# Rescheduling the Vector engine's kept-tile bias, fill bookkeeping and second-layer statistics in the attention loop

A Trainium2 kernel in raw Bass, reviewed for correctness before it was run.

## The reference

~~~python
import numpy as np
import jax
import jax.numpy as jnp
def _softmax(x, axis=-1):
    return jax.nn.softmax(x, axis=axis)
def _gelu(x):
    return jax.nn.gelu(x, approximate=True)
def _silu(x):
    return jax.nn.silu(x)
def _sigmoid(x):
    return jax.nn.sigmoid(x)
def _layernorm(x, axis=-1, eps=1e-5):
    m = jnp.mean(x, axis=axis, keepdims=True)
    v = jnp.var(x, axis=axis, keepdims=True)
    return (x - m) / jnp.sqrt(v + eps)
def _scatter_add(tgt, idx, src, axis=0):
    return tgt.at[idx].add(src)
def _segment_sum(src, seg, n):
    return jax.ops.segment_sum(src, seg, n)
kernel_name = 'mk_conv_preact_d2_conv_nchw256_75f7cd'
def setup_inputs(seed: int = 0):
    np.random.seed(seed)
    _w = jnp.asarray
    def _rec_inputs():
        import jax
        import jax.numpy as jnp
        _gk = jax.random.key(seed)
        x = -0.0002928 + 1 * jax.random.normal(jax.random.fold_in(_gk, 1), (4, 256, 64, 64), jnp.float32)
        return x
    x = _rec_inputs()
    def _L0_conv_setup():
        import jax, jax.numpy as jnp
        import numpy as np
        C = 256
        CK = C // 8
        key = jax.random.key(seed)
        ks = jax.random.split(key, 7)
        sc = 0.05
        x = jax.random.normal(ks[0], (4, C, 64, 64), dtype=jnp.float32)
        Wq = jax.random.normal(ks[1], (CK, C), dtype=jnp.float32) * sc
        bq = jax.random.normal(ks[2], (CK,), dtype=jnp.float32) * sc
        Wk = jax.random.normal(ks[3], (CK, C), dtype=jnp.float32) * sc
        bk = jax.random.normal(ks[4], (CK,), dtype=jnp.float32) * sc
        Wv = jax.random.normal(ks[5], (C, C), dtype=jnp.float32) * sc
        bv = jax.random.normal(ks[6], (C,), dtype=jnp.float32) * sc
        gamma = jnp.array([0.5], dtype=jnp.float32)
        return {'x': x, 'Wq': Wq, 'bq': bq, 'Wk': Wk, 'bk': bk, 'Wv': Wv, 'bv': bv, 'gamma': gamma}
    _L0_conv_all = _L0_conv_setup()
    _L0_conv_in = {k: v for k, v in _L0_conv_all.items() if k in ('Wq', 'bq', 'Wk', 'bk', 'Wv', 'bv', 'gamma', )}
    del _L0_conv_all
    def _L1_conv_setup():
        import jax, jax.numpy as jnp
        import numpy as np
        C_MID = 32
        _ROWS = np.concatenate([np.arange(C_MID - i) + i for i in range(C_MID)])
        _COLS = np.concatenate([np.arange(C_MID - i) for i in range(C_MID)])
        def _bn_relu(y, g, b, m, v, eps=1e-05):
            inv = g / jnp.sqrt(v + eps)
            return jax.nn.relu(y * inv[:, None, None] + (b - m * inv)[:, None, None])
        key = jax.random.key(seed)
        ks = jax.random.split(key, 14)
        B, Cin, H, W = (16, 256, 64, 64)
        mid, T, Cout = (C_MID, C_MID * (C_MID + 1) // 2, 256)
        return {'x': jax.random.normal(ks[0], (B, Cin, H, W), jnp.float32), 'w1': jax.random.normal(ks[1], (mid, Cin), jnp.float32) * 0.05, 'b1': jax.random.normal(ks[2], (mid,), jnp.float32) * 0.05, 'g1': jax.random.uniform(ks[3], (mid,), jnp.float32, 0.5, 1.5), 'be1': jax.random.normal(ks[4], (mid,), jnp.float32) * 0.1, 'm1': jax.random.normal(ks[5], (mid,), jnp.float32) * 0.1, 'v1': jax.random.uniform(ks[6], (mid,), jnp.float32, 0.5, 1.5), 'w2': jax.random.normal(ks[7], (Cout, T), jnp.float32) * 0.05, 'b2': jax.random.normal(ks[8], (Cout,), jnp.float32) * 0.05, 'g2': jax.random.uniform(ks[9], (Cout,), jnp.float32, 0.5, 1.5), 'be2': jax.random.normal(ks[10], (Cout,), jnp.float32) * 0.1, 'm2': jax.random.normal(ks[11], (Cout,), jnp.float32) * 0.1, 'v2': jax.random.uniform(ks[12], (Cout,), jnp.float32, 0.5, 1.5)}
    _L1_conv_all = _L1_conv_setup()
    _L1_conv_in = {k: v for k, v in _L1_conv_all.items() if k in ('w1', 'b1', 'g1', 'be1', 'm1', 'v1', 'w2', 'b2', 'g2', 'be2', 'm2', 'v2', )}
    del _L1_conv_all
    return {
        "x": x,
        "L0_conv_Wq": _L0_conv_in["Wq"],
        "L0_conv_bq": _L0_conv_in["bq"],
        "L0_conv_Wk": _L0_conv_in["Wk"],
        "L0_conv_bk": _L0_conv_in["bk"],
        "L0_conv_Wv": _L0_conv_in["Wv"],
        "L0_conv_bv": _L0_conv_in["bv"],
        "L0_conv_gamma": _L0_conv_in["gamma"],
        "L1_conv_w1": _L1_conv_in["w1"],
        "L1_conv_b1": _L1_conv_in["b1"],
        "L1_conv_g1": _L1_conv_in["g1"],
        "L1_conv_be1": _L1_conv_in["be1"],
        "L1_conv_m1": _L1_conv_in["m1"],
        "L1_conv_v1": _L1_conv_in["v1"],
        "L1_conv_w2": _L1_conv_in["w2"],
        "L1_conv_b2": _L1_conv_in["b2"],
        "L1_conv_g2": _L1_conv_in["g2"],
        "L1_conv_be2": _L1_conv_in["be2"],
        "L1_conv_m2": _L1_conv_in["m2"],
        "L1_conv_v2": _L1_conv_in["v2"],
    }
def reference(x, L0_conv_Wq, L0_conv_bq, L0_conv_Wk, L0_conv_bk, L0_conv_Wv, L0_conv_bv, L0_conv_gamma, L1_conv_w1, L1_conv_b1, L1_conv_g1, L1_conv_be1, L1_conv_m1, L1_conv_v1, L1_conv_w2, L1_conv_b2, L1_conv_g2, L1_conv_be2, L1_conv_m2, L1_conv_v2):
    import jax
    import jax.numpy as jnp
    def _L0_conv_ref(x, Wq, bq, Wk, bk, Wv, bv, gamma):
        import jax, jax.numpy as jnp
        import numpy as np
        C = 256
        CK = C // 8
        B, Cc, H, W = x.shape
        xf = x.reshape(B, Cc, H * W)
        f = jnp.einsum('kc,bcn->bkn', Wq, xf) + bq[None, :, None]
        g = jnp.einsum('kc,bcn->bkn', Wk, xf) + bk[None, :, None]
        h = jnp.einsum('oc,bcn->bon', Wv, xf) + bv[None, :, None]
        s = jnp.einsum('bki,bkj->bij', f, g)
        beta = jax.nn.softmax(s, axis=1)
        o = jnp.einsum('bci,bij->bcj', h, beta)
        o = gamma[0] * o
        return o.reshape(B, Cc, H, W)
    def _L1_conv_ref(x, w1, b1, g1, be1, m1, v1, w2, b2, g2, be2, m2, v2):
        import jax, jax.numpy as jnp
        import numpy as np
        C_MID = 32
        _ROWS = np.concatenate([np.arange(C_MID - i) + i for i in range(C_MID)])
        _COLS = np.concatenate([np.arange(C_MID - i) for i in range(C_MID)])
        def _bn_relu(y, g, b, m, v, eps=1e-05):
            inv = g / jnp.sqrt(v + eps)
            return jax.nn.relu(y * inv[:, None, None] + (b - m * inv)[:, None, None])
        y = jnp.einsum('bchw,oc->bohw', x, w1) + b1[:, None, None]
        y = _bn_relu(y, g1, be1, m1, v1)
        yb = jnp.transpose(y, (0, 2, 3, 1))
        rows = jnp.asarray(_ROWS)
        cols = jnp.asarray(_COLS)
        packed = yb[..., rows] * yb[..., cols]
        z = jnp.einsum('bhwt,ot->bohw', packed, w2) + b2[:, None, None]
        return _bn_relu(z, g2, be2, m2, v2)
    def _gn(v, G=32, eps=1e-5):
        B_, C_, H_, W_ = v.shape
        g = v.reshape(B_, G, C_ // G, H_, W_)
        m = jnp.mean(g, axis=(2, 3, 4), keepdims=True)
        s = jnp.var(g, axis=(2, 3, 4), keepdims=True)
        return ((g - m) / jnp.sqrt(s + eps)).reshape(v.shape)
    def _ln_c(v, eps=1e-6):
        m = jnp.mean(v, axis=1, keepdims=True)
        s = jnp.var(v, axis=1, keepdims=True)
        return (v - m) / jnp.sqrt(s + eps)
    def _ln_t(v, eps=1e-5):
        m = jnp.mean(v, axis=-1, keepdims=True)
        s = jnp.var(v, axis=-1, keepdims=True)
        return (v - m) / jnp.sqrt(s + eps)
    def _to_tokens(v):
        B_, C_, H_, W_ = v.shape
        return v.reshape(B_, C_, H_ * W_).transpose(0, 2, 1)
    def _from_tokens(t, like):
        B_, C_, H_, W_ = like.shape
        return t.transpose(0, 2, 1).reshape(B_, C_, H_, W_)
    x = x + _L0_conv_ref(_gn(x), L0_conv_Wq, L0_conv_bq, L0_conv_Wk, L0_conv_bk, L0_conv_Wv, L0_conv_bv, L0_conv_gamma)
    x = x + _L1_conv_ref(_gn(x), L1_conv_w1, L1_conv_b1, L1_conv_g1, L1_conv_be1, L1_conv_m1, L1_conv_v1, L1_conv_w2, L1_conv_b2, L1_conv_g2, L1_conv_be2, L1_conv_m2, L1_conv_v2)
    return x
_drawn_inputs = setup_inputs
def setup_inputs(seed=0):
    import zlib
    import numpy as np
    out = dict(_drawn_inputs(seed))
    spreads = {}
    factors = {}
    for name, (base, spread) in spreads.items():
        noise = np.random.default_rng([zlib.crc32(name.encode()), seed]).standard_normal(out[name].shape)
        drawn = base * np.exp(spread * noise) if base else spread * noise
        out[name] = jnp.asarray(drawn.astype(out[name].dtype))
    for name, factor in factors.items():
        out[name] = (out[name] * factor).astype(out[name].dtype)
    return out
~~~

## The kernel before

This version passed the check below.

Parts that the change does not touch are left out, as marked.

~~~python
from contextlib import ExitStack
import concourse.bass as bass
from concourse import mybir
B, C, HW = 4, 256, 4096
CK = C // 8
MID = 32
PAIRS = MID * (MID + 1) // 2
P = 128
CH = 512
NCH = HW // CH
NT = HW // P
QT = CH // P
H2 = C // P
GROUP = 8
REM = PAIRS - 4 * P
W2C = 4 * P + 96
GN_EPS = 1e-5
BN_EPS = 1e-5
GN_MAX = 182.0
TINY = 1e-30
F16_TOP = 2.0 ** 15
QK_TOP = 2.0 ** 14
M_ROWS = (2.0 ** 14, 2.0 ** 3, 2.0 ** -6)
KEPT_FROM = 2
TURNS_OF = (1, 2, 3, 4, 5, 0, 6, 7)
LO = 2.0 ** 11
EXP_SHIFT = 8.0
SLOTS = 3
LEAD = 5
GRING = 10
RING = 4
STEPS = NCH * NT
TURNS = MID // 2
V_BQ, V_BK, V_BV, V_GAMMA, V_B1, V_G1, V_BE1, V_M1, V_V1 = 0, 1, 2, 4, 5, 6, 7, 8, 9
V_B2, V_G2, V_BE2, V_M2, V_V2, V_FROW, V_LOW, V_N = 10, 12, 14, 16, 18, 20, 21, 22
def build(nc, x, wq, wk, wv, w1, w2, vec, ident, gmean, sel, out):
    f32, f16 = mybir.dt.float32, mybir.dt.float16
    ACT = mybir.ActivationFunctionType
    ALU = mybir.AluOpType
    AX = mybir.AxisListType.X
    ctx = ExitStack()
    with ctx:
        def sb(name, shape, dt):
            return ctx.enter_context(nc.sbuf_tensor(name, shape, dt))
        def sem(name):
            return ctx.enter_context(nc.semaphore(name))
# ... lines 47 to 87 left out
        turned = nc.dram_tensor("turned", (2, 2 * MID, CH), f32)
# ... lines 89 to 125 left out
        acc = [ctx.enter_context(nc.psum_tensor(f"acc{i}", [P, CH], f32)) for i in range(QT)]
        sps = [ctx.enter_context(nc.psum_tensor(f"sps{i}", [P, CH], f32)) for i in range(2)]
        tps = [ctx.enter_context(nc.psum_tensor(f"tps{i}", [P, CH], f32)) for i in range(2)]
# ... lines 129 to 146 left out
        t_mm = [sem("t_mm0"), sem("t_mm1")]
        t_free = [sem("t_free0"), sem("t_free1")]
        nm_ok = sem("nm_ok")
        m_pool = sem("m_pool")
# ... lines 151 to 181 left out
        NLOADS = 5
        LASTB = B - 1
        SHARED = NCH * LASTB
# ... lines 185 to 189 left out
        VORD = (6, 0, 1, 2, 3, 4, 5, 7)
        NORMED = ((0, 1), (3,), (2,), (5,), (4,), (7,), (6,), ())
        JOBS = [("first", 0, c) for c in range(NCH)]
# ... lines 193 to 203 left out
        JOB = {job: i for i, job in enumerate(JOBS)}
# ... lines 205 to 211 left out
        LAST_THERE = {job: next((j for j in JOBS[:i][::-1] if slot_of(j) == slot_of(job)), None)
                      for i, job in enumerate(JOBS)}
        SHARED_OUT = [("second", LASTB, c) for c in range(2, NCH)]
        BY_ACT = [("first", 0, c) for c in range(2, NCH)]
        BY_DVE = {job: sum(j not in BY_ACT for j in JOBS[:i + 1]) for i, job in enumerate(JOBS)}
        THROUGH = []
# ... lines 218 to 221 left out
        VISIT = {use: i for i, use in enumerate(THROUGH)}
# ... lines 223 to 230 left out
        def before(n):
            if n < SHARED:
                return n - 1 if 0 < n < SHARED - 1 else None
            return n - 2
        def y_made(n):
# ... lines 236 to 256 left out
        ORDER = (("x", 0), ("x", 1), ("x", 2), ("qk", 0), ("x", 3), ("v", 0, 0), ("v", 0, 1), ("max", 2), ("qk", 1),
# ... lines 258 to 263 left out
        EARLY = [(t, c) for c in range(NCH) for t in range(QT)] + [(QT, c) for c in range(NCH)]
        AHEAD = len(EARLY)
        ALL = B * NT * NCH
        FIRST_TILE = KEPT_FROM * QT
        TILES = B * NT
        kept_fill = {}
        def kept(u):
            return u // NT >= KEPT_FROM and u % NCH == 4
# ... lines 272 to 281 left out
        MADE = [u for u in range(B * STEPS) if not kept(u)]
        def step_of(v):
            return MADE[v]
        def tile_at(u, place):
            tile = (u + AHEAD - place) // NCH
            return tile if (u + AHEAD - place) % NCH == 0 and FIRST_TILE <= tile < TILES else None
        def tile_before(u, place):
            return tile_at(u - NCH, place)
        def half_of(job):
            return JOB[job] % 2 if job[0] == "first" else 0
# ... lines 292 to 302 left out
        STATS = {0: (8, 11, 15), 1: (11, 15, 21), 2: (11, 18)}
        @block.sync
        def _(sp):
# ... lines 306 to 354 left out
            def turn(tile):
                if tile < FIRST_TILE or tile >= TILES:
                    return
                sp.wait_ge(kl_ok, tile - FIRST_TILE + 1)
                G = tile // QT - 2
# ... lines 360 to 433 left out
        def _(dve):
            V = nc.vector
# ... lines 436 to 460 left out
            def magnitude(o, v, least, step=s):
                step(V.scalar_tensor_tensor(o, v, -1.0, v, ALU.mult, ALU.max))
                step(V.tensor_scalar(o, o, least, None, ALU.add))
            def moments(layer, n):
                if layer == 0 and n:
# ... lines 466 to 474 left out
                V.tensor_tensor(gin[layer][:, :, 1], bag[layer][:, :, 1], gmq[layer][:], ALU.add).then_inc(gn_in, 1)
            filled = [0, 0]
            def full(par):
                filled[par] += 1
                dve.wait_ge(t_mm[par], filled[par])
            def variance(layer, par):
                gs, gq, gv = gsb[layer], gmq[layer], gve[layer]
                full(par)
                V.tensor_copy(gs[:].rearrange("p h k -> p (h k)"), tps[par][:, 0:4]).then_inc(t_free[par], 1)
                dve.wait_ge(t_free[par], filled[par])
                g(V.tensor_tensor(gq[:], gs[:, :, 0], gs[:, :, 0], ALU.mult))
                g(V.tensor_tensor(gv[:], gs[:, :, 1], gq[:], ALU.subtract))
# ... lines 487 to 501 left out
            dve.wait_ge(set_pe, 1)
            s(V.tensor_scalar(esc[:], tps[1][:, 0:1], GN_MAX ** 2 / QK_TOP ** 2, None, ALU.mult))
            over_stats(V.reciprocal(col(K_C2), esc[:]))
            over_stats(V.reciprocal(col(K_BB), col(K_NQ)))
# ... lines 506 to 511 left out
            over_stats(V.tensor_tensor(col(K_BB), col(K_T), col(K_C2), ALU.mult))
            over_stats(V.tensor_scalar(wqn, wqn, col(K_A), None, ALU.mult))
            keys = slice(2 * CK, 4 * CK)
            over_stats(V.tensor_scalar(wqn[keys, :], wkn[keys, :], sc[keys, K_BB:K_BB + 1], None, ALU.mult))
            mark["scaled_qk"] = s.n
            over_stats(V.tensor_scalar(col(K_RV, 2), col(K_RV, 2), TINY, GN_MAX / F16_TOP, ALU.add, ALU.mult))
# ... lines 518 to 526 left out
            over_stats(V.tensor_scalar(mw[:, 6], mw[:, 0], 0.0, col(K_C2), ALU.mult, ALU.add))
            over_stats(V.tensor_scalar(mw[:, 6], mw[:, 6], EXP_SHIFT, None, ALU.mult))
            while counted[0] < H2 * NCH:
                first_stats()
# ... lines 531 to 541 left out
            def second_weights():
                dve.wait_ge(w1_in, 32)
                s(V.tensor_scalar(col(K_W), vc(V_V1), BN_EPS, None, ALU.add))
                yield
                s(V.tensor_scalar(col(K_W + 1, 2), vc(V_V2, 2), BN_EPS, None, ALU.add))
                mark["variances"] = s.n
                yield
# ... lines 549 to 555 left out
                for h in range(H2):
                    s(V.tensor_scalar(w2n[:, h], w2n[:, h], col(K_U + h), None, ALU.mult))
                    yield
                s(V.tensor_reduce(col(K_RS1), w1n, AX, ALU.add, apply_absolute_value=True))
# ... lines 560 to 567 left out
                yield
                s(V.tensor_scalar(w1n, w1n, col(K_U), None, ALU.mult))
                mark["scaled"] = s.n
                yield
                s(V.tensor_tensor(col(K_T1), vc(V_B1), vc(V_M1), ALU.subtract))
                s(V.scalar_tensor_tensor(col(K_T1), col(K_T1), col(K_INV1), vc(V_BE1), ALU.mult, ALU.add))
                yield
                magnitude(col(K_T), col(K_YB), 0.0)
                yield
                dve.wait_ge(set_act, 3)
                V.tensor_tensor(w1T[:, 1], tps[1][:, 0:256].rearrange("p (h c) -> p h c", h=2), w1T[:, 0], ALU.subtract)
                s(V.tensor_tensor(w2r[32:64, :], tps[1][32:64, C:2 * C], w2r[32:64, :], ALU.subtract))
                mark["part0"] = s.n
                yield
                s(V.tensor_scalar(col(K_YB), col(K_T), GN_MAX, None, ALU.mult))
                yield
                magnitude(col(K_U), col(K_T1), 1e-15)
                yield
                dve.wait_ge(set_act, 4)
                s(V.tensor_tensor(w2T[:, 1, 0:2], tps[1][:].rearrange("p (g c) -> p g c", g=2), w2T[:, 0, 0:2],
                                  ALU.subtract))
                mark["part1"] = s.n
                yield
                s(V.tensor_tensor(col(K_YB), col(K_YB), col(K_U), ALU.add))
                yield
                s(V.tensor_tensor(col(K_YB), col(K_YB), col(K_YB), ALU.mult))
                mark["squares"] = s.n
                yield
                dve.wait_ge(set_act, 5)
                s(V.tensor_tensor(w2T[:, 1, 2:4], tps[1][:].rearrange("p (g c) -> p g c", g=2), w2T[:, 0, 2:4],
                                  ALU.subtract))
                mark["weights"] = s.n
                yield
                s(V.tensor_tensor(col(K_INV2, 2), vc(V_G2, 2), col(K_W + 1, 2), ALU.mult))
                s(V.tensor_tensor(t2[:], vc(V_B2, 2), vc(V_M2, 2), ALU.subtract))
                yield
                s(V.tensor_tensor(t2[:], t2[:], col(K_INV2, 2), ALU.mult))
                s(V.tensor_tensor(t2[:], t2[:], vc(V_BE2, 2), ALU.add))
                yield
                s(V.tensor_tensor(col(K_INV2, 2), col(K_INV2, 2), col(K_MX, 2), ALU.mult))
                dve.wait_ge(set_pe, 7)
                s(V.tensor_scalar(col(K_T), tps[1][:, 8:9], 1.0 / F16_TOP, None, ALU.mult))
                mark["read"] = s.n
                s(V.reciprocal(col(K_A2), col(K_T)))
                mark["square"] = s.n
                yield
                dve.wait_ge(set_pool, 4)
                s(V.tensor_scalar(col(K_AA), col(K_AA), LO ** 0.5, None, ALU.mult))
                yield
                s(V.tensor_tensor(col(K_T), col(K_AA), col(K_AA), ALU.mult))
                s(V.reciprocal(col(K_IA), col(K_T)))
                yield
                s(V.tensor_scalar(sc2[:], col(K_INV2, 2), col(K_IA), LO, ALU.mult, ALU.mult))
                s(V.tensor_tensor(col(K_T), col(K_INV1), col(K_RS1), ALU.mult))
                yield
                s(V.tensor_tensor(s1a[:], col(K_T), col(K_AA), ALU.mult))
                s(V.tensor_tensor(t1a[:], col(K_T1), col(K_AA), ALU.mult))
                mark["scales"] = s.n
                yield
            SECOND = [(0, t) for t in (13, 14, 17, 19, 20, 23, 25, 27, 28)]
            SECOND += [(1, t) for t in (10, 13, 14, 17, 18, 19, 20, 21, 22, 23, 25, 27)]
            SECOND += [(2, t) for t in (10, 13, 14, 16)] + [(J, 11) for J in (3, 4, 5, 6)]
            def normed(job):
                kind, b, c = job
                layer, k = int(kind == "second"), JOB[job]
                if kind == "first" or kind != "second" and job not in VISIT:
                    dve.wait_ge(x_in[b % 2][c], 16 * (b // 2 + 1))
                if job in VISIT:
                    dve.wait_ge(xt_in, 16 * (VISIT[job] + 1))
                if k >= 2:
                    dve.wait_ge(xl_ok, kept_until(job))
                for h in range(1 if job in SHARED_OUT else H2):
                    src = xt[:, h] if job in VISIT else xb[b % 2][:, h, c * CH:(c + 1) * CH]
                    last = V.tensor_scalar(xn[half_of(job)][:, h], src, rstd[layer][:, h:h + 1], nbias[layer][:, h:h + 1],
                                           ALU.mult, ALU.add)
                last.then_inc(xn_ok, 1)
            def qk_low(b, c, bank):
                par = qk_set(b, c)
                dve.wait_ge(qk_hi, qk_made(b, c))
                if b or c >= 2:
                    dve.wait_ge(fg_in[par], spreads(b, c - 2) if c >= 2 else spreads(b - 1, NCH - 2))
                V.scalar_tensor_tensor(qkl[par], bank[:], (bqk2 if b else bqk)[:], qkh[par], ALU.add,
                                       ALU.subtract).then_inc(qk_lo, 1)
            def value_low(b, f, t, bank):
                dve.wait_ge(h_hi, 2 * b * NCH + f + 1)
                V.tensor_tensor(htl[:, t:t + 2], bank[:].rearrange("p (t c) -> p t c", t=2), hth[:, t:t + 2, 0:C],
                                ALU.subtract).then_inc(h_lo, 1)
            def piece_max(tile, c, par):
                full(par)
                V.reduce_max(mx[:, tile, c:c + 1], tps[par][:], AX).then_inc(t_free[par], 1)
            def step_piece(u):
                if u + AHEAD < ALL:
                    tile, place = divmod(u + AHEAD, NCH)
                    if place != 5 or tile < FIRST_TILE:
                        piece_max(tile % NT, TURNS_OF[place], 0)
            def kept_max(tile):
                filled[0] += 1
                kept_fill[tile] = filled[0]
                dve.wait_ge(t_free[0], filled[0])
                V.reduce_max(mx[:, tile % NT, 0:1], ks[:], AX).then_inc(kx_ok, 1)
            def kept_bias(tile):
                dve.wait_ge(kx_ok, tile - FIRST_TILE + 1)
                dve.wait_ge(t_free[0], filled[0])
                V.tensor_reduce(kn[:], mx[:, tile % NT], AX, ALU.max, negate=True).then_inc(kn_ok, 1)
                dve.wait_ge(kn_ok, tile - FIRST_TILE + 1)
                V.tensor_scalar(kbias[:], kn[:], mw[:, 6, 0:1], esc[:], ALU.add, ALU.mult).then_inc(kbias_ok, 1)
            def tile_max(G):
                if G:
                    dve.wait_ge(m_rows, G)
                for par in range(2):
                    dve.wait_ge(t_free[par], filled[par])
                if G >= KEPT_FROM:
                    dve.wait_ge(kx_ok, QT * (G - KEPT_FROM + 1))
                carry_wait()
                t = G % NCH * QT
                V.tensor_reduce(nm[:], mx[:, t:t + QT], AX, ALU.max, negate=True).then_inc(nm_ok, 1)
            def low_part(u):
                v = made(u)
                dve.wait_ge(p32_ok, v + 1)
                V.tensor_tensor(pl[:, v % SLOTS], p32[:, v % SLOTS], ph[:, v % SLOTS],
                                ALU.subtract).then_inc(pl_ok, 1)
            def divide(G, some):
                for j in some:
                    if j + 1 < QT:
                        dve.wait_ge(acc_mm, G * (QT - 1) + j + 1)
                    else:
                        dve.wait_ge(p_free, (G + 1) * NT)
                    V.reciprocal(rinv[:, j:j + 1], acc[j][:, C:C + 1]).then_inc(rinv_ok, 1)
                    if j >= 2:
                        dve.wait_ge(rinv_ok, G * QT + j + 1)
                        V.tensor_scalar(ot[:, j], acc[j][:, 0:C], rinv[:, j:j + 1], None,
                                        ALU.mult).then_inc(ot_dve, 1)
            def finish(G, h, par):
                b, J = divmod(G, NCH)
                full(par)
                dve.wait_ge(bv_ok, G + 1)
                at = slice(J * CH, (J + 1) * CH)
                V.scalar_tensor_tensor(xb[b % 2][:, h, at], tps[par][:], vout[:, h:h + 1], xb[b % 2][:, h, at],
                                       ALU.mult, ALU.add).then_inc(t_free[par], 1)
            def second_stats(G, h, par):
                b, J = divmod(G, NCH)
                dve.wait_ge(t_free[par], filled[par])
                ins = V.bn_stats(bst[1][:, h, J], xb[b % 2][:, h, J * CH:(J + 1) * CH])
                if J == NCH - 1 and h == H2 - 1:
                    ins.then_inc(st_ok[1], 1)
            def next_stats(b, c, h):
                use = ("stats", b, c)
                if h == 0:
                    if use in VISIT:
                        dve.wait_ge(xt_in, 16 * (VISIT[use] + 1))
                    else:
                        dve.wait_ge(x_in[b % 2][c], 16)
                src = xt[:, h] if use in VISIT else xb[b % 2][:, h, c * CH:(c + 1) * CH]
                ins = V.bn_stats(bst[0][:, h, c], src)
                if h == H2 - 1:
                    ins.then_inc(xt_free, 1)
            def product(n, grp):
                rows = rows_of(grp)
                dve.wait_ge(sel_mm, 5 * (n - SHARED) + grp + 1)
                V.tensor_tensor(product_at(n, grp), yb[set_of(n)][0:rows, :], product_at(n, grp),
                                ALU.mult).then_inc(pb_dve, 1)
            def product_low(n, grp):
                k = halves_set(n)
                dve.wait_ge(qh_ok, 5 * n + grp + 1)
                if grp < 4:
                    if grp == 0 and before(n) is not None:
                        dve.wait_ge(z_mm, 2 * (before(n) + 1))
                    V.scalar_tensor_tensor(ql[k][:, grp], qh[k][:, grp], -LO, product_at(n, grp), ALU.mult,
                                           ALU.add).then_inc(ql_ok, 1)
                else:
                    V.scalar_tensor_tensor(qh[k][64:96, 4], qh[k][64:96, 4], -LO, product_at(n, 4)[64:96, :],
                                           ALU.mult,
                                           ALU.add).then_inc(ql_ok, 1)
            def project():
                early = iter([(t, c, i % 2) for i, (t, c) in enumerate(EARLY)])
                made = 0
                for part in ORDER:
                    if part[0] == "x" and ("first", 0, part[1]) not in BY_ACT:
                        normed(("first", 0, part[1]))
                    if part == ("x", 1):
                        s(V.tensor_scalar(vout[:], col(K_RV, 2), vc(V_GAMMA), None, ALU.mult))
                        s(V.tensor_scalar(gbv[:], vc(V_BV, 2), vc(V_GAMMA), None, ALU.mult))
                        mark["gbv"] = s.n
                        s(V.tensor_copy(idh[:], idn[:]))
                        mark["half"] = s.n
                    if part[0] == "qk":
                        qk_low(0, part[1], sps[part[1] % 2])
                    if part[0] == "v":
                        c, k = part[1:]
                        value_low(0, 2 * c + k, c * QT + 2 * k, h_bank(c, k))
                    if part[0] == "max":
                        for _ in range(part[1]):
                            piece_max(*next(early))
                            made += 1
                            if made == QT * NCH:
                                tile_max(0)
            def values(b):
                G = b * NCH
                step_piece(G * NT - 1)
                if tile_at(G * NT - 1, NCH - 1) is not None:
                    kept_bias(tile_at(G * NT - 1, NCH - 1))
                divide(G - 1, range(QT))
                for f in range(2 * NCH):
                    value_low(b, f, VORD[f // 2] * QT + f % 2 * 2, value_bank(f))
                    if f in (1, 3, 5, 7):
                        normed(("v", b, VORD[RING + f // 2]))
                    if f == 2:
                        finish(G - 1, 0, 1)
                    if f == 4:
                        finish(G - 1, 1, 1)
                    if f in (5, 6):
                        second_stats(G - 1, f - 5, 1)
                    if f == 9:
                        moments(1, b - 1)
                    if f == 11:
                        low_part(G * NT)
                    if f == 13:
                        variance(1, 1)
                    if f == 15:
                        bias(second_norm(b - 1), 1)
            def attend(b):
                if b == 0:
                    low_part(0)
                for J in range(NCH):
                    G = b * NCH + J
                    n = (b - 1) * NCH + J
                    nxt = b < LASTB and 3 <= J <= 6
                    for t in range(NT):
                        u = G * NT + t
                        if t == 0 and J:
                            divide(G - 1, (0,))
                        if u and (t or J):
                            step_piece(u - 1)
                        if t == 24 and G + 1 < B * NCH:
                            tile_max(G + 1)
                        if t == 0 and J:
                            divide(G - 1, range(1, QT))
                        if (t + 1 < NT or J + 1 < NCH) and not kept(u + 1):
                            low_part(u + 1)
                        if (t or J) and tile_at(u - 1, NCH - 1) is not None:
                            kept_bias(tile_at(u - 1, NCH - 1))
                        if tile_at(u - 1, 5) is not None:
                            kept_max(tile_at(u - 1, 5))
                        if b == 0 and (J, t) in SECOND:
                            next(weights)
                        if b and n >= 1 and t in (3, 4, 7, 10, 12):
                            product_low(n - 1, (3, 4, 7, 10, 12).index(t))
                        if J and t in (5, 8):
                            finish(G - 1, (t - 5) // 3, 1)
                        if J and t in (6, 9):
                            second_stats(G - 1, (t - 6) // 3, 1)
                        if b and t in (13, 18)[:len(NORMED[J])]:
                            if J == 0 and t == 13:
                                dve.wait_ge(gn_ok, second_norm(b - 1) + 1)
                            normed(("second", b - 1, NORMED[J][(13, 18).index(t)]))
                        if nxt and t == 15:
                            normed(("qk", b + 1, 2 * (J - 3) + 1))
                        if nxt and t == 23:
                            qk_low(b + 1, 2 * (J - 3), tps[1])
                        if b < LASTB and J in STATS:
                            for i, at in enumerate(STATS[J]):
                                if t in (at, at + 1):
                                    next_stats(b + 1, 3 * J + i, t - at)
                        if b < LASTB and J == 2:
                            if t == 20:
                                moments(0, b + 1)
                            if t == 22:
                                variance(0, 1)
                            if t == 25:
                                bias(first_norm(b + 1), 0)
                            if t == 27:
                                dve.wait_ge(gn_ok, first_norm(b + 1) + 1)
                        if b < LASTB and 2 <= J <= 5 and t == 27:
                            normed(("qk", b + 1, 2 * (J - 2)))
                        if b < LASTB and J == NCH - 1 and t in (13, 16, 19, 22):
                            normed(("v", b + 1, VORD[(13, 16, 19, 22).index(t)]))
            project()
            weights = second_weights()
            attend(0)
            for b in range(1, B):
                values(b)
                attend(b)
            LG = B * NCH - 1
            divide(LG, range(QT))
            for h in range(H2):
                finish(LG, h, h)
            for h in range(H2):
                second_stats(LG, h, h)
            moments(1, LASTB)
            product_low(SHARED - 1, 0)
            variance(1, 0)
            for grp in range(1, 3):
                product_low(SHARED - 1, grp)
            bias(second_norm(LASTB), 1)
            dve.wait_ge(gn_ok, second_norm(LASTB) + 1)
            normed(("second", LASTB, 0))
            for grp in range(3, 5):
                product_low(SHARED - 1, grp)
            normed(("second", LASTB, 1))
            k = set_of(SHARED)
            dve.wait_ge(yh_ok, 1)
            V.tensor_tensor(yst[k], yb[k], yst[k], ALU.subtract).then_inc(yl_ok, 1)
            product(SHARED, 0)
            product(SHARED, 1)
            product_low(SHARED, 0)
            normed(("second", LASTB, 2))
            for grp in range(2, 5):
                product(SHARED, grp)
                product_low(SHARED, grp - 1)
            product_low(SHARED, 4)
            for c in range(NCH - 1):
                n = SHARED + c
                product(n + 1, 0)
                if c + 3 < NCH:
                    normed(("second", LASTB, c + 3))
                for grp in range(1, 5):
                    product(n + 1, grp)
                    product_low(n + 1, grp - 1)
                product_low(n + 1, 4)
            dve.wait_ge(z_ok, 2 * B * NCH)
            o = z_half(B * NCH - 1, 1)
            V.tensor_tensor(o, o, xb[LASTB % 2][:, 1, HW - CH:HW], ALU.add).then_inc(res_dve, 1)
        @block.gpsimd
        def _(pool):
            tt = nc.gpsimd.tensor_tensor
            nc.gpsimd.memset(exps[:, 0:3], -0.5)
            nc.gpsimd.memset(exps[:, 3:4], 0.5)
            nc.gpsimd.memset(mrow[:], 0.0)
            nc.gpsimd.memset(hth[:, :, C:C + 1], 1.0)
            for i in range(3):
                nc.gpsimd.memset(mw[:, i], M_ROWS[i])
                nc.gpsimd.memset(mw[:, 3 + i], 1 / M_ROWS[i])
            nc.gpsimd.memset(ones, 1.0).then_inc(set_pool, 1)
            pool.wait_ge(set_pool, 1)
            pool.wait_ge(set_dve, mark["ratio"])
            tt(sc[:, K_A:K_A + 1], sc[:, K_T:K_T + 1], exps[:, 3:4], ALU.pow).then_inc(set_pool, 1)
            def power(k, layer):
                pool.wait_ge(gn_var, k + 1)
                tt(rstd[layer][:], gve[layer][:], exps[:, 0:2], ALU.pow).then_inc(gn_pow, 1)
            def halves_low(n):
                k = set_of(n)
# ... lines 909 to 936 left out
            def kept_low(tile):
                if tile < FIRST_TILE or tile >= TILES:
                    return
                pool.wait_ge(kp_ok, tile - FIRST_TILE + 1)
# ... lines 941 to 1026 left out
        def _(act):
            A = nc.scalar.activation
# ... lines 1029 to 1049 left out
            def high(job):
                kind, b, c = job
                layer, k = int(kind == "second"), JOB[job]
                if c == 0:
                    act.wait_ge(gn_ok, (second_norm(b) if layer else first_norm(b)) + 1)
                if kind == "first" or kind != "second" and job not in VISIT:
                    act.wait_ge(x_in[b % 2][c], 16 * (b // 2 + 1))
                if job in VISIT:
# ... lines 1058 to 1083 left out
            def qk_high(b, c, bank):
                par = qk_set(b, c)
                act.wait_ge(qk_mm, qk_made(b, c))
                if b or c >= 2:
                    act.wait_ge(fg_in[par], spreads(b, c - 2) if c >= 2 else spreads(b - 1, NCH - 2))
                A(qkh[par], bank[:], ACT.Identity, bias=(bqk2 if b else bqk)[:]).then_inc(qk_hi, 1)
# ... lines 1090 to 1102 left out
            def keep(tile):
                act.wait_ge(t_mm[0], kept_fill[tile])
                if tile > FIRST_TILE:
                    act.wait_ge(kl_ok, tile - FIRST_TILE)
                A(ks[:], tps[0][:], ACT.Copy).then_inc(t_free[0], 1)
            def kept_powers(tile):
                act.wait_ge(kbias_ok, tile - FIRST_TILE + 1)
# ... lines 1110 to 1127 left out
            def product_high(n, grp):
# ... lines 1129 to 1131 left out
                else:
                    act.wait_ge(pb_dve, 5 * (n - SHARED) + grp + 1)
                if grp == 0 and before(n) is not None:
                    act.wait_ge(z_mm, 2 * (before(n) + 1))
                if n == SHARED - 1 and grp == 0:
# ... lines 1137 to 1156 left out
            def values(b):
                G = b * NCH
# ... lines 1159 to 1169 left out
            def attend(b):
                for J in range(NCH):
                    G, n = b * NCH + J, (b - 1) * NCH + J
                    nxt = b < LASTB and 3 <= J <= 6
                    for t in range(NT):
                        u = G * NT + t
                        if (b == 0 or J or t > 1) and not kept(u):
                            powers(u)
                        if tile_at(u - 2, 5) is not None:
                            keep(tile_at(u - 2, 5))
                        if tile_before(u, 4) is not None:
                            kept_powers(tile_before(u, 4))
                        if b == 0 and (J, t) in ((1, 20), (1, 23), (2, 11)):
# ... lines 1183 to 1254 left out
        def _(pe):
# ... lines 1256 to 1272 left out
            def free(par):
                if freed[par]:
                    pe.wait_ge(t_free[par], freed[par])
            def fill(ins, par):
                freed[par] += 1
# ... lines 1278 to 1283 left out
            def queries_keys(job, bank):
# ... lines 1285 to 1287 left out
                for i in range(H2):
                    for w, v in ((0, xh), (0, xl), (1, xh)):
                        last = mm(bank[:], wqkT[:, w, i], v[:, slot_of(job), i], start=(i == 0 and w == 0 and v is xh),
                                  stop=(i == H2 - 1 and w == 1))
                last.then_inc(qk_mm, 1)
            def queries_keys_two(b, c, bank):
                slots = [slot_of(("qk", b, c + e)) for e in range(2)]
                pe.wait_ge(xl_ok, JOB["qk", b, c + 1] + 1)
                for i in range(H2):
                    for w, v in ((0, xh), (0, xl), (1, xh)):
                        for e in range(2):
                            last = mm(bank[64 * e:64 * e + 64], wqkT[:, w, i, CK:3 * CK], v[:, slots[e], i],
                                      start=(i == 0 and w == 0 and v is xh), stop=(i == H2 - 1 and w == 1))
                last.then_inc(qk_mm, 1)
            def value_pair(job, k, bank):
# ... lines 1303 to 1305 left out
                for e in range(2):
                    t = (2 * k + e) * P
                    for i in range(H2):
                        for w, v in ((0, xh), (1, xh), (0, xl)):
                            last = mm(bank[:, e * C:(e + 1) * C], v[:, slot, i, t:t + P], wvT[:, w, i],
                                      start=(i == 0 and w == 0 and v is xh), stop=(i == H2 - 1 and v is xl))
                last.then_inc(h_mm, 1)
            def piece(b, tile, c, par):
# ... lines 1314 to 1353 left out
            def project_two(n, bank):
                jobs = [("second", n // NCH, n % NCH + e) for e in range(2)]
                pe.wait_ge(xl_ok, max(JOB[job] for job in jobs) + 1)
                for i in range(H2):
                    for w, v in ((0, xh), (0, xl), (1, xh)):
                        for e, job in enumerate(jobs):
                            last = mm(bank[2 * MID * e:2 * MID * (e + 1)], w1T[:, w, i, 0:2 * MID],
                                      v[:, slot_of(job), i], start=(i == 0 and w == 0 and v is xh),
                                      stop=(i == H2 - 1 and w == 1))
                last.then_inc(y_mm, 1)
# ... lines 1364 to 1428 left out
            def values(b):
                G = b * NCH
# ... lines 1431 to 1449 left out
            def attend(b):
                for J in range(NCH):
                    G, n = b * NCH + J, (b - 1) * NCH + J
                    nxt = b < LASTB and 3 <= J <= 6
                    for t in range(NT):
                        u = G * NT + t
                        if u + 2 < B * STEPS and not kept(u + 2):
                            if t + 2 == NT:
                                pe.wait_ge(m_ok, G + 2)
# ... lines 1459 to 1482 left out
                        else:
# ... lines 1484 to 1493 left out
                            if t == 0 and J == 0 and b:
                                pe.wait_ge(h_lo, 2 * (G + NCH))
                            if t or J == 0 or b:
                                step_piece(u)
                            if not kept(u):
                                pe.wait_ge(pl_ok, v + 1)
                            for j in range(QT):
# ... lines 1501 to 1591 left out
            for c in range(NCH):
# ... lines 1593 to 1600 left out
                for grp in range(5):
                    if c or grp >= 2:
                        both_halves(n, grp, banks)
                    if grp < 4:
# ... lines 1605 to 1610 left out
def kernel(x, L0_conv_Wq, L0_conv_bq, L0_conv_Wk, L0_conv_bk, L0_conv_Wv, L0_conv_bv, L0_conv_gamma,
# ... lines 1612 to 1639 left out
    for k, v in ((V_BQ, L0_conv_bq), (V_BK, L0_conv_bk)):
        vec[:, k] = np.tile(np.asarray(v), 4)
    vec[:, V_GAMMA] = np.asarray(L0_conv_gamma)[0]
    for k, v in ((V_B1, L1_conv_b1), (V_G1, L1_conv_g1), (V_BE1, L1_conv_be1), (V_M1, L1_conv_m1),
                 (V_V1, L1_conv_v1)):
        vec[:, k] = np.tile(np.asarray(v), 4)
# ... lines 1646 to 1650 left out
    arrays = {
        "x": np.ascontiguousarray(np.asarray(x).reshape(B, C, HW)),
        "wq": np.tile(np.asarray(L0_conv_Wq), (4, 1)),
        "wk": np.tile(np.asarray(L0_conv_Wk), (4, 1)),
        "wv": np.ascontiguousarray(np.asarray(L0_conv_Wv).reshape(H2, P, C).transpose(1, 0, 2)),
        "w1": np.tile(np.asarray(L1_conv_w1), (4, 1)),
# ... lines 1657 to 1663 left out
    args = [nc.dram_tensor(k, a.shape, mybir.dt.from_np(a.dtype), kind="ExternalInput").ap()
            for k, a in arrays.items()]
    args.append(nc.dram_tensor("out", (B, C, HW), mybir.dt.float32, kind="ExternalOutput").ap())
# ... lines 1667 to 1670 left out
~~~

## The change

For tiles whose scores ACT keeps in `ks`, the Vector engine takes a maximum, forms the exponent bias `kbias`, and ACT raises the powers from it. The change forms that bias one step later in the attention loop, which also removes the special call at the start of `values(b)`. The fill number of a kept piece is now recorded in `step_piece`, when that piece's turn comes, and `kept_max` only waits for it. The second half's `bn_stats` moves from step 9 to step 11, so the Vector engine's work is spread more evenly.

~~~diff
--- before.py
+++ after.py
@@ -659,12 +659,13 @@
                 if u + AHEAD < ALL:
                     tile, place = divmod(u + AHEAD, NCH)
                     if place != 5 or tile < FIRST_TILE:
                         piece_max(tile % NT, TURNS_OF[place], 0)
+                    else:
+                        filled[0] += 1
+                        kept_fill[tile] = filled[0]
             def kept_max(tile):
-                filled[0] += 1
-                kept_fill[tile] = filled[0]
-                dve.wait_ge(t_free[0], filled[0])
+                dve.wait_ge(t_free[0], kept_fill[tile])
                 V.reduce_max(mx[:, tile % NT, 0:1], ks[:], AX).then_inc(kx_ok, 1)
             def kept_bias(tile):
                 dve.wait_ge(kx_ok, tile - FIRST_TILE + 1)
                 dve.wait_ge(t_free[0], filled[0])
@@ -763,10 +764,8 @@
                                 tile_max(0)
             def values(b):
                 G = b * NCH
                 step_piece(G * NT - 1)
-                if tile_at(G * NT - 1, NCH - 1) is not None:
-                    kept_bias(tile_at(G * NT - 1, NCH - 1))
                 divide(G - 1, range(QT))
                 for f in range(2 * NCH):
                     value_low(b, f, VORD[f // 2] * QT + f % 2 * 2, value_bank(f))
                     if f in (1, 3, 5, 7):
@@ -803,20 +802,20 @@
                         if t == 0 and J:
                             divide(G - 1, range(1, QT))
                         if (t + 1 < NT or J + 1 < NCH) and not kept(u + 1):
                             low_part(u + 1)
-                        if (t or J) and tile_at(u - 1, NCH - 1) is not None:
-                            kept_bias(tile_at(u - 1, NCH - 1))
+                        if tile_at(u - 1 - 1, NCH - 1) is not None:
+                            kept_bias(tile_at(u - 1 - 1, NCH - 1))
                         if tile_at(u - 1, 5) is not None:
                             kept_max(tile_at(u - 1, 5))
                         if b == 0 and (J, t) in SECOND:
                             next(weights)
                         if b and n >= 1 and t in (3, 4, 7, 10, 12):
                             product_low(n - 1, (3, 4, 7, 10, 12).index(t))
                         if J and t in (5, 8):
                             finish(G - 1, (t - 5) // 3, 1)
-                        if J and t in (6, 9):
-                            second_stats(G - 1, (t - 6) // 3, 1)
+                        if J and t in (6, 11):
+                            second_stats(G - 1, (t - 6) // 5, 1)
                         if b and t in (13, 18)[:len(NORMED[J])]:
                             if J == 0 and t == 13:
                                 dve.wait_ge(gn_ok, second_norm(b - 1) + 1)
                             normed(("second", b - 1, NORMED[J][(13, 18).index(t)]))
~~~

## The check

The check is the build for the chip, then a run in the instruction-level simulator with its race detector on. The run must end, and the outputs must be finite and agree with the reference within bounds. The ways it can end:

A. it passes
B. a data race: two accesses to the same memory (SBUF, PSUM or DRAM) that nothing orders, a PSUM bank conflict among them
C. a semaphore race: a wait that different increments can meet, or an increment or clear that is not ordered with a wait and can change what the wait sees
D. deadlock or hang: instructions wait on each other for ever, whether the build finds the cycle, the simulator stops, or the run times out
E. NaN or inf turns up in an output or on the way
F. wrong values: finite, but they differ from the reference by more than the check allows
G. a read of memory that was never written or still holds another tile's data, or an access out of bounds
H. the build refuses the kernel: no space, an operand or instruction that the hardware rules do not allow, or a check of the builder such as low-precision accumulation
I. the chip stops the program with an error

## The review, before the run

Constants: `NCH`=8, `NT`=32, `AHEAD`=40, `FIRST_TILE`=8, `TILES`=128. Place p of a tile is issued at step u = 8·tile − 40 + p. Place 5 is therefore at 8·tile−35 and place 7 at 8·tile−33.

**Fill numbers.** DVE runs `step_piece(u-1)` at iteration u.
- The new `else` branch fires at iteration 8·tile−34, and `kept_max(tile_at(u - 1, 5))` runs in that same iteration.
- The tile index agrees on both sides: `divmod(u-1+40, 8)` gives (tile, 5).
- These iterations have t ≡ 6 mod 8, so the guard `u and (t or J)` always holds. The call in `values` is place 7 and never takes the branch.
- Only `low_part` runs between the two calls. `tile_max` is at t=24 and `kept_bias` at t ≡ 1, so nobody reads `filled[0]` while it is one higher than before.
- `kept_fill` has the same values for tiles 8 to 127, and it is filled before the ACT block uses it in `keep`. No key is missing and no count shifts.

**`t_free[0]`.** DVE's `piece_max` and ACT's `keep` both increment it. PE's `free(par)` waits for each release before the next fill, so the increments stay in order and no wait can be met by the wrong one.

**`kept_bias` coverage.** `tile_at(u - 1 - 1, 7)` selects u = 8·tile−31.
- Tile 8 falls at u=33 and tile 127 at u=985, so each of the 120 tiles is visited once.
- At u=1 the formula gives tile 4, which is filtered to None.
- The boundary tile 4G+4, formerly handled in `values(b)`, now falls at J=0, t=1 of `attend(b)`.

**Data in `kept_bias`.** All eight columns of `mx[:, tile % NT]` are complete. Column 0 is covered by `kx_ok`, the others by `dve.wait_ge(t_free[0], filled[0])`. That wait now also includes place 0 of the next tile, which is DVE's own earlier `piece_max`. The row is not rewritten for 248 steps.

**`kbias` overwrite.** ACT reads the previous tile's bias in `kept_powers` at step 8·tile−36. Before DVE writes at 8·tile−31, `low_part(u + 1)` has waited for `p32_ok` of step 8·tile−30, which follows that read on ACT. The order is stronger than before.

**Deadlock.** ACT needs `kbias_ok` at 8·tile−28, three steps after DVE now supplies it. Inside `attend` the newly preceding DVE waits are:
- `step_piece` of the next place, and `low_part` two steps past the old site; both are ahead of that ACT point.
- The t=8 `finish`, whose `bv_ok` count was already met at t=5.
- `next(weights)` at (2,16), which waits `set_pe` 7. Tile 14 belongs to group 3, so PE should not need it there.
- The t=16 `normed` call, which waits on loads and `xl_ok`.

At a batch boundary all of `values(b)` now precedes the bias of tile 4G+4, including the `gn_pow` chain in `variance` and `bias`. A cycle would need Pool's `kept_low(4G+4)`, or sync's `turn(4G+4)`, to sit before something `values(b)` waits for. That bias is consumed only at t=4 of the following `attend`, so work listed in time order has no such inversion. The Pool and sync loops are not shown, so **this place deserves the least trust**.

**Statistics.** For t in (6, 11), `(t - 6) // 5` gives h=0 and h=1.
- `finish` for h=1 is at t=8, and `second_stats` waits `t_free[1] >= filled[1]`.
- No other fill of bank 1 is counted between t=8 and t=11; `variance(0, 1)` is at t=22.
- `st_ok[1]` is signalled only for J=7, from `values` or the tail, so `moments` is unaffected.
- The `xb` chunk read at t=11 should next be overwritten only by a much later batch's load.

Shapes, dtypes, arithmetic and memory allocation are unchanged, so numerics and build limits should hold.

Chances: A 88%, B 2%, C 1.5%, D 6%, E 0.3%, F 1%, G 0.7%, H 0.4%, I 0.1%.

Forecast: A.

## The result

The version passed the check. It also gave the right result on a Trainium2 chip.

## Which parts matter

Each of these was run through the same check:

- the change without its part at lines 663 to 666 (from `def kept_max(tile):`) of the kernel before: passed the check
- the change without its part at lines 767 to 768 (from `if tile_at(G * NT - 1, NCH - 1) is not None:`) of the kernel before: failed with a data race ("RaceCondition: Single-core race (core 0) / READ(kn) without proper synchronization with prior op WRITE(kn) which is DVE instruction #906, but this READ is only synchronized with DVE instructions through #904. / Prior Instruction I-3035 : DVE TensorReduce wait:S[t_free0]>=278 out=[dt.float32@kn_set:[[1, 128], [1, 1]]] in=[dt.float32@mx_set+32:[[256, 128], [1, 8]]] op=AluOpType.max axis=AxisListType.X negate=True  update:S[kn_ok]++1")
- the change without its part at lines 807 to 808 (from `if (t or J) and tile_at(u - 1, NCH - 1) is not None:`) of the kernel before: deadlocked ("DeadlockException: Deadlock detected! / simulate(): machine quiescent with 50 timeline(s) still parked — deadlock: /   core 0 I-10906: parked on SemWait { wait: SyncWait { sync_type: semaphore, id: 164, ant_name: Some("kbias_ok"), wait_mode: sem_ge_imm, wait_value: Some(29), wait_reg: None }, receive_overhead_ns: 4 }")

## Why

The change moves work in time without changing which tiles are served or how often each semaphore rises. The runs show that two of its parts hold only together.

**One bias per kept tile.** `tile_at(u - 1 - 1, NCH - 1)` selects tile k at u = 8·k−31. Tiles 8 to 127 fall on u = 33 to 985, each once. The old loop served tile k at u = 8·k−32, and its guard `(t or J)` skipped the first step of a batch. Tile 36 would fall there, at u = 256, so `values(1)` served it through `tile_at(G * NT - 1, NCH - 1)`. Tiles 68 and 100 were the same case in the next two batches. At the new place tile 36 falls on u = 257 (b=1, J=0, t=1), inside the loop, and the call in `values` has to go.

**With the call in `values` kept**, tile 36 gets its bias twice.
- Before tile 36, `kn_ok` stands at 28. The first call raises it to 29, and both calls wait for `tile - FIRST_TILE + 1` = 29.
- In the second call that wait is already met, so nothing orders `V.tensor_scalar(kbias[:], kn[:], ...)` after its own `V.tensor_reduce(kn[:], ...)`.
- The detector reported exactly a READ(kn) against that TensorReduce. Its input `mx_set+32` is row 4 at eight columns per row, hence a tile with remainder 4 modulo 32, as 36 has.
- From there on `kn_ok` and `kbias_ok` would each run ahead: by one up to tile 68, which is doubled in the same way, by two up to tile 100 and by three after it. This is counted from the code; its further effects were not run.

**With the loop's call left at its old step** and the call in `values` removed, nobody serves tile 36.
- ACT reaches `kept_powers(36)` at `tile_before(u, 4)`, u = 260, and waits for `kbias_ok` to reach 29.
- The increment belonged between DVE's work for tile 35 and tile 37, and it is missing from the code. DVE is not late and there is no cycle over that increment.
- The tool shows an instruction parked on a wait for `kbias_ok` to reach 29.

**Order in the full version.** DVE writes the bias of tile 36 at u = 257, before ACT's use at u = 260. All columns of the `mx` row are covered by `kx_ok` and by `dve.wait_ge(t_free[0], filled[0])`. The latter also takes in place 0 of the next tile, which DVE has already issued itself.

**Fill bookkeeping.** The new `else` in `step_piece` fires at iteration 8·k−34, the same one in which `kept_max(k)` runs, with only `low_part` between them. `kept_fill` therefore holds the same numbers as before. The run without this part passed, so the other parts do not depend on it. That run is taken to have undone the `else` as well. Had the `else` stayed beside the old lines, `filled[0]` would have risen twice per kept tile, above the real count of `t_free[0]`.

**Second-layer statistics.** `(t - 6) // 5` gives 0 at t=6 and 1 at t=11. `finish` for h=1 is at t=8, and no other fill of bank 1 is counted before t=11. A divisor of 6 would have given h=0 twice and left half of `bst[1]` unwritten for that chunk (not run).

**Not settled.** The statistics move was not run apart from the rest. The Pool and sync loops are not printed, so their part in freedom from deadlock rests on the passing run. No timing is shown.

## On a chip

The result states that this version also gave the right values on a Trainium2 chip, but not how many runs that rests on; no chip run of the two failing variants is shown. The Trainium skill's page "VectorE: DVE Perf Modes" says that a Vector instruction reading what the one before it wrote can see stale data without a semaphore, so the `kn_ok` wait between the two halves of `kept_bias` is needed on silicon as well.

## The review in hindsight

The forecast of A was right. The deciding step was the coverage count: u = 8·tile−31, "each of the 120 tiles is visited once", with tile 4G+4 moved from `values(b)` to J=0, t=1. The two failing runs agree with that count, since both failures sit on a tile of that kind.

The fill-number step was also right: "Only `low_part` runs between the two calls" means the two forms of the bookkeeping are equal, and the run without that part passed.

The review gave deadlock 6% and rested it on cycles through `kept_low` and `turn`, whose loops are left out. The nearer deadlock was a bias served by nobody, and the coverage count had already closed it. It did not spell out that removing the call in `values` and moving the call in the loop are safe only together, though its count implies it. Its list of the DVE waits that newly precede the bias is not complete: `STATS[0]` starts with 8, so `next_stats` at J=0, t=8, with its wait for a load, now also comes before the bias at t=9. The passing run shows that this did no harm.

## What to carry to other kernels

When a step in a software pipeline is moved by one trip, list the trips at the seams between outer loops and check that each item is served exactly once, special calls outside the loop included. An item served twice can let a wait on a counted semaphore pass on the earlier increment, which the detector here reported as a data race. An item served by nobody can leave a consumer waiting for a count that never comes, which here was a deadlock. Treat the moved call and the removed special call as one edit.
